# A change to a kernel

A Trainium2 kernel in Tile. Each change is traced through the code before it is run; then its result is given, and at the end why.

## The inputs

From the reference program:

~~~python
kernel_name = 'mk_vit_tower_d2_tok_img256_9cb0e7'
~~~

The reference program's inputs, by name, type and shape:

~~~text
x: float32 [4, 3, 224, 224]
L0_tok_ln1_g: float32 [192]
L0_tok_ln1_b: float32 [192]
L0_tok_W1: float32 [192, 256]
L0_tok_b1: float32 [256]
L0_tok_ln2_g: float32 [256]
L0_tok_ln2_b: float32 [256]
L0_tok_Wp1: float32 [256, 256]
L0_tok_bp1: float32 [256]
L0_tok_lnp_g: float32 [256]
L0_tok_lnp_b: float32 [256]
L0_tok_Wp2: float32 [256, 256]
L0_tok_bp2: float32 [256]
L0_attn_gamma: float32 [256]
L0_attn_beta: float32 [256]
L0_attn_Wq: float32 [256, 256]
L0_attn_Wk: float32 [256, 256]
L0_attn_Wv: float32 [256, 256]
L0_attn_Wg: float32 [256, 256]
L0_attn_bg: float32 [256]
L0_attn_Wo: float32 [256, 256]
L0_attn_bo: float32 [256]
L0_ffn_router_w1: float32 [256, 128]
L0_ffn_router_b1: float32 [128]
L0_ffn_router_w2: float32 [128, 6]
L0_ffn_router_b2: float32 [6]
L0_ffn_expert_w1: float32 [6, 256, 256]
L0_ffn_expert_b1: float32 [6, 256]
L0_ffn_expert_w2: float32 [6, 256, 256]
L0_ffn_expert_b2: float32 [6, 256]
L0_ffn_expert_w3: float32 [6, 256, 256]
L0_ffn_expert_b3: float32 [6, 256]
L1_attn_W_qkv: float32 [256, 768]
L1_attn_b_qkv: float32 [768]
L1_attn_W_out: float32 [256, 256]
L1_attn_b_out: float32 [256]
L1_ffn_sW1: float32 [256, 256]
L1_ffn_sb1: float32 [256]
L1_ffn_sW2: float32 [256, 128]
L1_ffn_sb2: float32 [128]
L1_ffn_sW3: float32 [128, 256]
L1_ffn_sb3: float32 [256]
L1_ffn_eW1: float32 [4, 256, 128]
L1_ffn_eb1: float32 [4, 128]
L1_ffn_eW2: float32 [4, 128, 64]
L1_ffn_eb2: float32 [4, 64]
L1_ffn_eW3: float32 [4, 64, 256]
L1_ffn_eb3: float32 [4, 256]
L1_ffn_gW: float32 [256, 4]
L1_ffn_gb: float32 [4]
~~~

## The kernel

This version passes the check below. Parts that the changes do not touch are left out, as marked.

~~~python
import math
from contextlib import ExitStack
import concourse.bass as bass
import concourse.tile as tile
from concourse import mybir
from concourse.masks import make_identity
from concourse._compat import with_exitstack
F32 = mybir.dt.float32
I32 = mybir.dt.int32
AF = mybir.ActivationFunctionType
ALU = mybir.AluOpType
AX = mybir.AxisListType
P = 128
TT = 112
NI = 4
TPI = 7
NT = NI * TPI
SEQ = TPI * TT
TOK = NI * SEQ
REP = 3
D = 256
PATCH = 8
CH = 3
HP = 28
PD = CH * PATCH * PATCH
KP = PD // 2
GT = 4
GN = GT * TT
HALF = SEQ // 2
E0 = 6
# ... lines 31 to 36 stand in the diff
XROWS = DUMMY + BLK
EW = 6 * D + 4
HEADS = 8
CHEAD = D // HEADS
@with_exitstack
def tile_vit_tower(ctx: ExitStack, tc: tile.TileContext, a: dict, out: bass.AP):
    nc = tc.nc
    const = ctx.enter_context(tc.tile_pool(name="const", bufs=1))
# ... lines 45 to 51 stand in the diff
        return psum.tile([P, 512], F32, tag="ps", name=name)
    turn = [0]
    def copy_out(dst, src):
        turn[0] += 1
        if turn[0] % 2:
            nc.scalar.copy(dst, src)
        else:
            nc.vector.tensor_copy(dst, src)
    def bias_relu(dst, src, bias):
# ... lines 61 to 65 left out
    ident = const.tile([P, P], F32, tag="ident", name="ident")
# ... lines 67 to 71 left out
    ones = const.tile([P, 1], F32, tag="ones", name="ones")
# ... lines 73 to 85 left out
    before = const.tile([TT, TT], F32, tag="before", name="before")
# ... lines 87 to 93 left out
    NQ = QMAX * E0
# ... lines 95 to 102 left out
    blk = const.tile([NQ, NBLK], F32, tag="blk", name="blk")
    for i in range(NBLK):
        nc.vector.memset(blk[:, i : i + 1], float(i))
    shift = const.tile([1, 3, NBLK], F32, tag="shift", name="shift")
    nc.vector.memset(shift, 0.0)
    nc.vector.memset(shift[:, 0, :], float(DUMMY))
    tcol = const.tile([NQ, 4], F32, tag="tcol", name="tcol")
    pt = ps_tile("ptable")
# ... lines 111 to 113 left out
    rows = {}
    plan = []
    def want(key, src, n, width=P):
        rows[key] = sum(k for _, k, _ in plan)
# ... lines 118 to 134 left out
    for src, n, width in plan:
        nc.gpsimd.dma_start(out=stage[r0 : r0 + n, :width], in_=src)
        r0 += n
    cols = const.tile([P, nrows], F32, tag="cols", name="cols")
    def col(key, i=0, n=P):
        return cols[:n, rows[key] + i : rows[key] + i + 1]
    def col2(key):
        return cols[:, rows[key] : rows[key] + 2]
    def spread(pool, key, src, eng=nc.gpsimd):
        n = src.shape[0]
        t = pool.tile([TT, n], F32, tag=key, name=key)
        eng.dma_start(out=t, in_=src.partition_broadcast(TT))
        return t
    def weight(pool, key, src, p=P, eng=nc.sync):
        k, n = src.shape
        t = pool.tile([p, k // p, n], F32, tag=key, name=key)
# ... lines 151 to 160 stand in the diff
    tokp = tok.enter_context(tc.tile_pool(name="tok", bufs=1))
    WID = HP * PATCH
    CY = CH * PATCH
    img = tokp.tile([TT, 32, WID], F32, tag="img", name="img")
    for b in range(NI):
        eng = nc.scalar if b % 2 else nc.sync
        eng.dma_start(
            out=img[b * HP : (b + 1) * HP, :CY, :].rearrange("h (c p) w -> h c (p w)", c=CH),
# ... lines 169 to 176 left out
    dram = ctx.enter_context(tc.tile_pool(name="dram", bufs=1, space=bass.MemoryType.DRAM))
    xrows = dram.tile([XROWS, D], F32, tag="xrows", name="xrows")
    yrows = dram.tile([XROWS, D], F32, tag="yrows", name="yrows")
# ... lines 180 to 210 left out
    def ln_stats(src, n, twice=False):
# ... lines 212 to 227 left out
    def normalised(src, n, twice=False):
# ... lines 229 to 237 left out
            pt = ps_tile("pt")
# ... lines 239 to 243 left out
    def mm_t(n, w, wcols, xT, name, chunks=2):
        pm = ps_tile(name)
# ... lines 246 to 251 left out
    def mm_rows(tiles, xT, w, name, chunks=2):
        pm = ps_tile(name)[:TT].rearrange("p (t d) -> p t d", t=2)
# ... lines 254 to 261 left out
    def halves(tiles):
        return [tiles[i : i + 2] for i in range(0, len(tiles), 2)]
# ... lines 264 to 267 left out
    def turn_patches(k):
        for c in range(2):
            pt = ps_tile("ptp")
            for j in range(GT):
                for g in range(4):
                    nc.tensor.matmul(
                        pt[32 * g : 32 * (g + 1), j * TT : (j + 1) * TT],
                        img[:, :, (k * GT + j) * PATCH + 4 * c + g], ident[:TT, :TT],
                        start=True, stop=True,
                    )
            nc.scalar.copy(
                pT[:, c, :, k * GT : (k + 1) * GT],
# ... lines 280 to 294 stand in the diff
                W1g[:, i, :], W1[:, i, :], gbT[:, i, 0:1], None, ALU.mult
            )
        pw = ps_tile("pbw")[:TT, :D]
        for i in range(2):
            nc.tensor.matmul(pw, bb[:, i, :], W1[:, i, :], start=(i == 0), stop=(i == 1))
        pm = ps_tile("pw1m")[:KP, :D]
        for i in range(2):
            nc.tensor.matmul(
                pm, allones[:KP, :KP], W1g[:, i, :], start=(i == 0), stop=(i == 1)
            )
        nc.vector.tensor_tensor(b1, pw, b1, ALU.add)
        for i in range(2):
# ... lines 307 to 313 stand in the diff
                nc.tensor.matmul(
                    pp[:, i, :], perm[:, half, i].rearrange("p g k -> p (g k)"),
                    W1g[:, half, :], start=(half == 0), stop=(half == 1),
                )
# ... lines 318 to 346 stand in the diff
        nc.vector.tensor_reduce(div4, by4, AX.X, ALU.add)
        by_x = ident[:KP, :KP].rearrange("p (y x c) -> p x c y", x=PATCH, c=CH)
        for half in range(2):
            for i in range(2):
                nc.vector.tensor_copy(
                    perm[:, half, i, :, :CY].rearrange("p g (c y) -> p g c y", c=CH)[
# ... lines 353 to 356 left out
        for k in range(HP // GT):
            if k == 5:
                W1g = first_layer()
# ... lines 360 to 362 left out
        rtok = patch_scales(pst)
# ... lines 364 to 367 left out
    def added(pm_of, dst, bias, stats, scale=None):
# ... lines 369 to 372 left out
        for two in halves(range(GT)):
            pm = pm_of(two)
# ... lines 375 to 400 left out
    def turned_rows(xn, func, g, b):
        xT = tokw.tile([P, 2, GN], F32, tag=f"xT{g}", name=f"xT{g}")
        def put(c, pt):
            nc.scalar.activation(xT[:, c, :], pt, func, scale=col(g, c), bias=col(b, c))
        transposed(xn, GT, put)
        return xT
    second, third = {}, {}
    def tokenize(g):
        if 1 <= g <= len(groups):
            tT = turned_rows(second.pop(g - 1), AF.Identity, "ln2_g", "ln2_b")
        if g >= 2:
# ... lines 412 to 418 stand in the diff
            )
        if 1 <= g <= len(groups):
            y2 = tokw.tile([TT, GT, D], F32, tag="y2", name="y2", bufs=1)
            stats2 = added(
                lambda two: mm_rows(two, lambda c, j: tT[:, c, cut(j, 1)], Wp1, "pwp1"),
# ... lines 424 to 438 left out
    def top2(lg, n, E, w):
        def b(x):
            return x.unsqueeze(2).to_broadcast([TT, n, E])
        def t3(tag, e=E):
            return small.tile([TT, GT, e], F32, tag=f"{tag}{E}", name=tag)[:, :n, :]
        def t2(tag):
            return small.tile([TT, GT], F32, tag=tag, name=tag)[:, :n]
# ... lines 446 to 477 left out
    def centred_weights():
        qkw = Wqkv[:, :, : 2 * D].rearrange("p c (i d) -> p c i d", i=2)
        mean = w1p.tile([P, 2, 2], F32, tag="mean", name="mean")
        nc.vector.tensor_reduce(mean, qkw, AX.X, ALU.add)
        nc.vector.tensor_scalar(mean, mean, 1.0 / D, None, ALU.mult)
        nc.vector.tensor_tensor(
            qkw, qkw, mean.unsqueeze(3).to_broadcast([P, 2, 2, D]), ALU.subtract
        )
        qkb = bqkv[:, : 2 * D].rearrange("p (i d) -> p i d", i=2)
        meanb = w1p.tile([TT, 2], F32, tag="meanb", name="meanb")
        nc.vector.tensor_reduce(meanb, qkb, AX.X, ALU.add)
        nc.vector.tensor_scalar(meanb, meanb, 1.0 / D, None, ALU.mult)
        nc.vector.tensor_tensor(
            qkb, qkb, meanb.unsqueeze(2).to_broadcast([TT, 2, D]), ALU.subtract
        )
    def layer1_weights():
        WvT = w1p.tile([P, 2, D], F32, tag="WvT", name="WvT")
        pt = ps_tile("pwv").rearrange("p (k i) -> p k i", k=2)
# ... lines 496 to 502 left out
        Wvo = w1p.tile([P, 2, D], F32, tag="Wvo", name="Wvo")
        for c in range(2):
# ... lines 505 to 510 left out
            nc.scalar.copy(Wvo[:, c, :], pw)
        bvs = w1p.tile([P, 2, P], F32, tag="bvs", name="bvs")
        for k in range(2):
            nc.vector.tensor_copy(bvs[:, k, :], col("bv", k).to_broadcast([P, P]))
        bvo = w1p.tile([P, D], F32, tag="bvo", name="bvo")
        pw = ps_tile("pbvo")[:, :D]
        for k in range(2):
            nc.tensor.matmul(pw, bvs[:, k, :], Wout[:, k, :], start=(k == 0), stop=(k == 1))
        nc.vector.tensor_copy(bvo, pw)
        bres = bout
# ... lines 521 to 530 stand in the diff
    by_hand = {ENG.DVE, ENG.PE, ENG.Activation}
    qTs, gates, atts, oTs, sums, rows0, turned0, logits0, picked, mixed = ({} for _ in range(10))
    pqs, pgs = {}, {}
    scatters = []
    def q_mm(s, o):
        if s >= NI:
            return
        pqs[s, o] = [
            mm_t(
                HALF, Wq, slice(o * P, (o + 1) * P),
                lambda c: mT[:, c, s * SEQ + i * HALF :][:, :HALF], "pq",
            )
            for i in range(2)
        ]
    def q_copy(s, o):
# ... lines 546 to 552 stand in the diff
        pgs[s, o] = [
            mm_t(
                HALF, Wg, slice(o * P, (o + 1) * P),
                lambda c: mT[:, c, s * SEQ + i * HALF :][:, :HALF], "pg",
            )
            for i in range(2)
        ]
    def gate_act(s, o):
        gate = gates[s, o] = attr.tile([P, SEQ], F32, tag="gate", name="gate")
        for i, pg in enumerate(pgs.pop((s, o))):
            nc.scalar.activation(
                gate[:, i * HALF : (i + 1) * HALF], pg, AF.Tanh, bias=bgh[:, o : o + 1], scale=0.5
            )
    def products(s, o, ts=range(NI)):
        if s >= NI:
            return
# ... lines 569 to 575 stand in the diff
            )
    def weights_of_images(s):
        pl = psum_s.tile([P, 512], F32, tag="pss", name="pl")
        nc.tensor.matmul(
            pl[:, : 2 * NI], headmask, atts[s].rearrange("p o t -> p (o t)"),
            start=True, stop=True,
        )
        plv = pl[:, : 2 * NI].rearrange("p (o t) -> p o t", t=NI)
        w = atts[s] = small.tile([P, 2, NI], F32, tag="att", name="att")
        mx = small.tile([P, 2], F32, tag="mx0", name="mx0")
# ... lines 586 to 593 left out
    def first_value(s, o, n0, n, eng):
        if s not in oTs:
            oTs[s] = attr.tile([P, 2, SEQ], F32, tag="oT", name="oT")
        acc, v, w = oTs[s][:, o, n0 : n0 + n], vT[:, o, n0 : n0 + n], atts[s][:, o, 0:1]
        if eng is nc.scalar:
            nc.scalar.activation(acc, v, AF.Copy, scale=w)
        else:
            nc.vector.tensor_scalar(acc, v, w, None, ALU.mult)
    def values(s, o, n0, n, ts=range(1, NI)):
        acc = oTs[s][:, o, n0 : n0 + n]
        for t in ts:
            nc.vector.scalar_tensor_tensor(
                acc, vT[:, o, t * SEQ + n0 : t * SEQ + n0 + n], atts[s][:, o, t : t + 1], acc,
                ALU.mult, ALU.add,
            )
        if NI - 1 in ts:
            nc.vector.scalar_tensor_tensor(
                acc, gates[s, o][:, n0 : n0 + n], 1.0, acc, ALU.add, ALU.mult
            )
    def attended(s, two):
        if s not in sums:
            sums[s] = [
                small.tile([TT, TPI], F32, tag=tag, name=tag) for tag in ("nm7", "ss7", "r7")
            ]
        nm, ss, r = sums[s]
        pm = mm_rows(two, lambda c, j: oTs[s][:, c, cut(j, 1)], Wo, "pwo")
# ... lines 620 to 631 left out
    def scales_of(u):
        b, j0, n = u
        nm, ss, r = (x[:, j0 : j0 + n] for x in sums[b])
        nc.scalar.activation(r, ss, AF.Sqrt, scale=1.0 / D, bias=eps[:TT])
    def shifts_of(u):
        b, j0, n = u
        nm, ss, r = (x[:, j0 : j0 + n] for x in sums[b])
        nc.vector.reciprocal(r, r)
        nc.vector.tensor_tensor(nm, nm, r, ALU.mult)
    def rows_of_part(u, both=False):
# ... lines 642 to 648 stand in the diff
            if both and j % 2:
                nc.vector.tensor_scalar(dst, src, v, m, ALU.mult, ALU.add)
            else:
                nc.scalar.activation(dst, src, AF.Identity, scale=v, bias=m)
# ... lines 653 to 655 left out
    def turn_part(u, both=False):
        b, j0, n = u
        def put(c, pt):
            dst = xT[:, c, cut(k, m)]
            if both and c:
                nc.vector.tensor_copy(dst, pt)
            else:
                nc.scalar.copy(dst, pt)
        xT = turned0[u] = route.tile([P, 2, SEQ], F32, tag="xT0", name="xT0")
        for k, m in pieces(u):
            transposed(rows0[b][:, j0 + k : j0 + k + m], m, put)
    def router(u):
        xT = turned0[u]
        rT = turned0[u] = route.tile([P, SEQ], F32, tag="rT0", name="rT0")
        for k, m in pieces(u):
            nc.scalar.activation(
                rT[:, cut(k, m)],
                mm_t(m * TT, rw1, slice(0, P), lambda c: xT[:, c, cut(k, m)], "pr"),
                AF.Relu, bias=col("router_b1"),
            )
    def router_logits(u):
        b, j0, n = u
        rT = turned0.pop(u)
        pr = psum_s.tile([P, 512], F32, tag="pss", name="plg")
        for j in range(n):
            nc.tensor.matmul(
                pr[:TT, j * E0 : (j + 1) * E0], rT[:, cut(j, 1)], rw2, start=True, stop=True
            )
        logits0[u] = pr[:TT, : n * E0].rearrange("p (j e) -> p j e", e=E0)
    running = [None]
# ... lines 686 to 727 left out
        running[0] = tiles[:, n, :]
        picked[u] = sel, tiles
        mixed[u] = lg, second
    def count(u):
        b, j0, n = u
        sel, tiles = picked[u]
        pc = psum_s.tile([P, 512], F32, tag="pss", name="pcount")
        out_ = pc[:TT, : n * E0]
        for k in range(2):
            nc.tensor.matmul(
                out_, before, sel[:, k].rearrange("p j e -> p (j e)"), start=(k == 0), stop=False
            )
        nc.tensor.matmul(
            out_, allones, tiles[:, :n, :].rearrange("p j e -> p (j e)"), start=False, stop=True
        )
        picked[u] = sel, out_.rearrange("p (j e) -> p j e", e=E0)
    def send(u):
# ... lines 745 to 752 left out
        place = small.tile([TT, 2, n], F32, tag="place7", name="place7")
        nc.vector.tensor_reduce(place, sel, AX.X, ALU.add)
        nc.vector.tensor_copy(pos[:, :, t0 : t0 + n], place)
        for j in range(n):
            for k in range(2):
                put = nc.gpsimd.indirect_dma_start(
                    out=xrows[:, :],
                    out_offset=bass.IndirectOffsetOnAxis(
                        ap=pos[:, k, t0 + j : t0 + j + 1], axis=0
                    ),
                    in_=rows0[b][:, j0 + j, :], in_offset=None,
# ... lines 764 to 770 stand in the diff
        nc.scalar.activation(second, second, AF.Exp)
    def mix2(u):
        b, j0, n = u
        lg, second = mixed[u]
        z = small.tile([TT, n], F32, tag="z7", name="z7")
        nc.vector.tensor_reduce(z, lg, AX.X, ALU.add)
        nc.vector.reciprocal(z, z)
        nc.vector.scalar_tensor_tensor(second, second, 1.0, z, ALU.subtract, ALU.mult)
        nc.scalar.activation(second, second, AF.Exp)
    def mix3(u):
        b, j0, n = u
        t0 = b * TPI + j0
        lg, second = mixed.pop(u)
        first = wk[:, 0, t0 : t0 + n]
        z = small.tile([TT, n], F32, tag="z7", name="z7")
        nc.vector.tensor_scalar(z, second, 1.0, None, ALU.add)
        nc.vector.reciprocal(first, z)
        nc.vector.tensor_tensor(wk[:, 1, t0 : t0 + n], second, first, ALU.mult)
# ... lines 789 to 801 left out
    def keys_values(g):
        t0 = groups[g][0]
        at = cut(t0, GT)
        def put(c, pt):
# ... lines 806 to 811 left out
        for w, dst in ((Wk, kT), (Wv, vT)):
# ... lines 813 to 821 left out
    with tc.manual_schedule(engines=by_hand):
# ... lines 823 to 826 left out
        for g in range(1, len(groups)):
# ... lines 828 to 831 left out
                    q_copy(0, o)
            t, rest = divmod((g + 1) * GT, TPI)
            if rest < GT and g + 1 < len(groups):
# ... lines 835 to 848 stand in the diff
            gate_act(s, 0)
            if s == 0:
                for o in range(2):
                    products(0, o, [NI - 1])
            else:
                products(s, 1, range(2))
            if u:
                shifts_of(u)
                rows_of_part(u)
# ... lines 858 to 865 stand in the diff
                router(u)
# ... lines 867 to 873 stand in the diff
                mix2(past)
            if u:
                choose(u)
# ... lines 877 to 978 stand in the diff
    eW1 = [weight(fw1, f"eW1_{e}", a["L1_ffn_eW1"][e]) for e in range(E1)]
    eW2 = fw1.tile([P, E1, 64], F32, tag="eW2", name="eW2")
    nc.sync.dma_start(out=eW2, in_=a["L1_ffn_eW2"].rearrange("e k n -> k e n"))
    eW3 = fw1.tile([P, E1 // 2, D], F32, tag="eW3", name="eW3")
    nc.sync.dma_start(out=eW3, in_=a["L1_ffn_eW3"].rearrange("(r i) k n -> (i k) r n", i=2))
    gW = fw1.tile([P, 2, 32], F32, tag="gW", name="gW")
    nc.vector.memset(gW, 0.0)
    nc.sync.dma_start(out=gW[:, :, :E1], in_=a["L1_ffn_gW"].rearrange("(c p) n -> p c n", p=P))
    gb = spread(fw1, "gb", a["L1_ffn_gb"])
    lastb = fw1.tile([P, D], F32, tag="lastb", name="lastb")
    for j in range(GT):
        nc.gpsimd.dma_start(out=lastb[32 * j : 32 * j + E1], in_=a["L1_ffn_eb3"])
        nc.gpsimd.dma_start(
            out=lastb[32 * j + E1 : 32 * j + E1 + 1], in_=a["L1_ffn_sb3"].unsqueeze(0)
        )
# ... lines 994 to 1000 stand in the diff
    xTs, qTs, uks, qks, sums, gs, kvos, stats, ys = ({} for _ in range(9))
    def fetch(u):
        if u >= len(units):
            return
        b, j0, n = units[u]
        y = ys[u] = lina.tile([TT, GT, 2, D], F32, tag="ys", name="ys", bufs=3)
        for j in range(n):
            for k in range(2):
                t = b * TPI + j0 + j
# ... lines 1010 to 1031 left out
    def normalise(u):
# ... lines 1033 to 1041 left out
        for j in range(n):
            nc.vector.tensor_scalar(
                xa[:, j, :D], h[:, t0 + j, :], mv[:, j, 0:1], r[:, j : j + 1],
                ALU.subtract, ALU.mult,
            )
        nc.vector.tensor_tensor(
            h[:, t0 : t0 + n, :], h[:, t0 : t0 + n, :], over(bres, n), ALU.add
        )
    def x_t(u):
# ... lines 1051 to 1159 stand in the diff
            for u, wait in ((0, 4), (1, 3)):
                j = i - 1 - after[u] - wait
                if 0 <= j < units[u][2]:
                    stats_one(u, j)
                elif j == units[u][2]:
                    normalise(u)
# ... lines 1166 to 1174 stand in the diff
        nc.vector.memset(w, 0.0)
        nc.vector.memset(w[:, :, E1 : E1 + 1], 1.0)
    xns, xT1s, wTs, wbs = {}, {}, {}, {}
# ... lines 1178 to 1180 left out
    def turn_rows(g):
        if g < len(groups):
            xT = xT1s[g] = early.tile([P, 2, GN], F32, tag="xT1", name="xT1")
            transposed(xns.pop(g), GT, lambda c, pt: copy_out(xT[:, c, :], pt))
    def gate(g):
        if g >= len(groups):
            return
        xT = xT1s[g]
        pg = psum_s.tile([P, 512], F32, tag="pss", name="pgate")[:, :TT]
# ... lines 1190 to 1197 left out
        pt = psum_s.tile([P, 512], F32, tag="pss", name="pgT1")[:TT, :P]
# ... lines 1199 to 1204 left out
    def weights_out(g):
        if g >= len(groups):
            return
        pt = psum_s.tile([P, 512], F32, tag="pss", name="pws")[:, :TT]
# ... lines 1209 to 1227 left out
    late = [early]
    lin = linear.enter_context(tc.tile_pool(name="lin", bufs=2, reuse_waits="tile"))
    def q_k(u):
        n = units[u][2]
        xT = xTs[u]
# ... lines 1233 to 1284 left out
        qT = qTs[u] = lin.tile([P, 2, GN], F32, tag="lqT", name="lqT", bufs=3)
# ... lines 1286 to 1288 left out
        pn = psum_s.tile([P, 512], F32, tag="pss", name="pn")
# ... lines 1290 to 1313 left out
        pt = ps_tile("pgT").rearrange("p (i c) -> p i c", i=2)
# ... lines 1315 to 1336 left out
        xT, qT, kvo = xTs.pop(u), qTs.pop(u), kvos[b]
        for two in halves(range(n)):
# ... lines 1339 to 1386 left out
    with tc.tile_pool(name="ffn1", bufs=2) as work:
        late[0] = work
# ... lines 1389 to 1469 left out
~~~

## The check

Each version is built for the chip and then run in the instruction-level simulator with its race detector on. The run must end, and the outputs must be finite and agree with the reference within bounds. A version can fail by a data race, a semaphore race, a deadlock, NaN or inf, wrong values, a read of memory that it has not written, or a refusal by the build. The simulator fills memory that was never written with NaN and refuses most reads of bytes that still belong to an earlier tile. Tile gives a tile its slot at its first write; tiles of one tag take their slots in the order in which the code first writes them, while other ready work may be reordered; a deadlock over slots is found when the kernel is built.

## Change 1, to the kernel above

~~~diff
--- before.py
+++ after.py
@@ -31,6 +31,7 @@
 E1 = 4
 BLK = 256
 NBLK = (2 * TOK - E0) // BLK + E0
+NEARLY = -(-(2 * 2 * SEQ - E0 * (BLK - 1)) // BLK)
 QMAX = -(-TOK // BLK)
 CAP = QMAX * BLK
 DUMMY = E0 * CAP
@@ -45,7 +46,7 @@
     res = ctx.enter_context(tc.tile_pool(name="res", bufs=1))
     small = ctx.enter_context(tc.tile_pool(name="small", bufs=3))
     layer0 = ctx.enter_context(ExitStack())
-    wts = layer0.enter_context(tc.tile_pool(name="wts", bufs=1, side="right"))
+    wts = layer0.enter_context(tc.tile_pool(name="wts", bufs=1))
     psum = ctx.enter_context(tc.tile_pool(name="psum", bufs=7, space=bass.MemoryType.PSUM))
     psum_s = ctx.enter_context(tc.tile_pool(name="psum_s", bufs=1, space=bass.MemoryType.PSUM))
     def ps_tile(name):
@@ -151,10 +152,10 @@
         eng.dma_start(out=t, in_=src.rearrange("(c p) n -> p c n", p=p))
         return t
     attention = ctx.enter_context(ExitStack())
-    attw = attention.enter_context(tc.tile_pool(name="attw", bufs=1))
+    attw = attention.enter_context(tc.tile_pool(name="attw", bufs=1, side="right"))
+    vT = attw.tile([P, 2, TOK], F32, tag="vT", name="vT")
     norm = [None]
-    mid = ctx.enter_context(ExitStack())
-    attr = mid.enter_context(tc.tile_pool(name="attr", bufs=2, side="right"))
+    attr = attention.enter_context(tc.tile_pool(name="attr", bufs=2, side="right"))
     front = ctx.enter_context(ExitStack())
     tokw = front.enter_context(tc.tile_pool(name="tokw", bufs=2, side="right"))
     tok = ctx.enter_context(ExitStack())
@@ -280,15 +281,15 @@
                 pt[:, :GN].rearrange("p (w q) -> p q w", w=GT),
             )
     def first_layer():
-        gbT = tokw.tile([KP, 2, 2], F32, tag="gbT", name="gbT", bufs=1)
+        gbT = tokp.tile([KP, 2, 2], F32, tag="gbT", name="gbT")
         pt = ps_tile("pgb")
         for i in range(2):
             nc.tensor.transpose(
                 pt[:KP, 2 * i : 2 * i + 2], ln1[:, i * KP : (i + 1) * KP], ident[:2, :2]
             )
         nc.vector.tensor_copy(gbT.rearrange("p i k -> p (i k)"), pt[:KP, :4])
-        bb = tokw.tile([KP, 2, TT], F32, tag="bb", name="bb", bufs=1)
-        W1g = tokw.tile([KP, 2, D], F32, tag="W1g", name="W1g", bufs=1)
+        bb = tokp.tile([KP, 2, TT], F32, tag="bb", name="bb")
+        W1g = tokp.tile([KP, 2, D], F32, tag="W1g", name="W1g")
         for i in range(2):
             nc.vector.tensor_copy(bb[:, i, :], gbT[:, i, 1:2].to_broadcast([KP, TT]))
             nc.vector.tensor_scalar(
@@ -307,7 +308,7 @@
             nc.vector.scalar_tensor_tensor(
                 W1g[:, i, :], pm, -1.0 / PD, W1g[:, i, :], ALU.mult, ALU.add
             )
-        Wc = tokw.tile([P, 2, D], F32, tag="Wc", name="Wc", bufs=1)
+        Wc = tokp.tile([P, 2, D], F32, tag="Wc", name="Wc")
         pp = ps_tile("pwc").rearrange("p (i d) -> p i d", i=2)
         for i in range(2):
             for half in range(2):
@@ -318,29 +319,29 @@
         nc.vector.tensor_copy(Wc, pp)
         return Wc
     def patch_scales(st):
-        d = tokw.tile([TT, HP], F32, tag="pd", name="pd", bufs=1)
-        v = tokw.tile([TT, HP], F32, tag="pv", name="pv", bufs=1)
+        d = tokp.tile([TT, HP], F32, tag="pd", name="pd")
+        v = tokp.tile([TT, HP], F32, tag="pv", name="pv")
         nc.vector.tensor_tensor(d, st[:, :, 1], st[:, :, 4], ALU.subtract)
         nc.vector.tensor_tensor(v, st[:, :, 2], st[:, :, 5], ALU.add)
         nc.vector.scalar_tensor_tensor(d, d, PD / 4.0, d, ALU.mult, ALU.mult)
         nc.vector.tensor_tensor(v, v, d, ALU.add)
         nc.scalar.activation(v, v, AF.Sqrt, bias=eps[:TT], scale=1.0 / PD)
         nc.vector.reciprocal(v, v)
-        rr = tokw.tile([TT, 4, HP], F32, tag="rr", name="rr", bufs=1)
+        rr = tokp.tile([TT, 4, HP], F32, tag="rr", name="rr")
         nc.vector.tensor_tensor(
             rr, v.unsqueeze(1).to_broadcast([TT, 4, HP]),
             mod4.unsqueeze(2).to_broadcast([TT, 4, HP]), ALU.mult,
         )
         pr = ps_tile("pr1")[:TT, :NT]
         nc.tensor.matmul(pr, rr.rearrange("p b w -> p (b w)"), div4, start=True, stop=True)
-        rtok = tokw.tile([TT, NT], F32, tag="rtok", name="rtok", bufs=1)
+        rtok = tokp.tile([TT, NT], F32, tag="rtok", name="rtok")
         nc.vector.tensor_copy(rtok, pr)
         return rtok
-    mod4 = tokw.tile([TT, 4], F32, tag="mod4", name="mod4", bufs=1)
-    div4 = tokw.tile([TT, NT], F32, tag="div4", name="div4", bufs=1)
+    mod4 = tokp.tile([TT, 4], F32, tag="mod4", name="mod4")
+    div4 = tokp.tile([TT, NT], F32, tag="div4", name="div4")
     by4 = ident[:TT, :TT].rearrange("p (j b) -> p j b", b=4)
-    perm = tokw.tile([KP, 2, 2, 4, 32], F32, tag="perm", name="perm", bufs=1)
-    pst = tokw.tile([TT, HP, 6], F32, tag="pst", name="pst", bufs=1)
+    perm = tokp.tile([KP, 2, 2, 4, 32], F32, tag="perm", name="perm")
+    pst = tokp.tile([TT, HP, 6], F32, tag="pst", name="pst")
     with tc.manual_schedule(engines={mybir.EngineType.DVE, mybir.EngineType.PE}):
         nc.vector.memset(perm, 0.0)
         nc.vector.tensor_reduce(mod4, by4.rearrange("p j b -> p b j"), AX.X, ALU.add)
@@ -412,7 +413,7 @@
             sT = turned_rows(third.pop(g - 2), AF.Silu, "lnp_g", "lnp_b")
         if g < len(groups):
             t0 = groups[g][0]
-            y = tokw.tile([TT, GT, D], F32, tag="y", name="y", bufs=1)
+            y = tokp.tile([TT, GT, D], F32, tag="y", name="y")
             stats = added(
                 lambda two: mm_rows(two, lambda c, j: pTf[:, c, cut(t0 + j, 1)], W1g, "pw1"),
                 y, b1, True, lambda j: rtok[:, t0 + j : t0 + j + 1],
@@ -521,10 +522,13 @@
         nc.vector.tensor_tensor(bres, bout, bvo[:TT], ALU.add)
         return Wvo, bvo, bres
     scale = REP / math.sqrt(CHEAD) / math.sqrt(REP * SEQ)
-    att = attention.enter_context(tc.tile_pool(name="att", bufs=1, reuse_waits="tile"))
-    kT = att.tile([P, 2, TOK], F32, tag="kT", name="kT")
-    mT = att.tile([P, 2, TOK], F32, tag="mT", name="mT")
-    vT = att.tile([P, 2, TOK], F32, tag="vT", name="vT")
+    keys = layer0.enter_context(tc.tile_pool(name="keys", bufs=1, reuse_waits="tile"))
+    kq = keys.tile([P, 2 * TOK + 4 * SEQ], F32, tag="kq", name="kq")
+    kT = kq[:, : 2 * TOK].rearrange("p (c n) -> p c n", c=2)
+    qT2 = kq[:, 2 * TOK :].rearrange("p (s c n) -> p s c n", s=2, c=2)
+    att = ctx.enter_context(ExitStack())
+    attm = att.enter_context(tc.tile_pool(name="attm", bufs=2, reuse_waits="tile"))
+    mT = attm.tile([P, 2, TOK], F32, tag="mT", name="mT", bufs=1)
     bgh = small.tile([P, 2], F32, tag="bgh", name="bgh", bufs=1)
     nc.vector.tensor_scalar(bgh, col2("bg"), 0.5, None, ALU.mult)
     ENG = mybir.EngineType
@@ -546,7 +550,7 @@
         if s >= NI:
             return
         if o == 0:
-            qTs[s] = attr.tile([P, 2, SEQ], F32, tag="qT", name="qT")
+            qTs[s] = qT2[:, s % 2]
         for i, pq in enumerate(pqs.pop((s, o))):
             nc.scalar.copy(qTs[s][:, o, i * HALF : (i + 1) * HALF], pq)
     def gate_mm(s, o):
@@ -569,7 +573,7 @@
         if s not in atts:
             atts[s] = small.tile([P, 2, NI], F32, tag="part", name="part")
         for t in ts:
-            prod = attr.tile([P, SEQ], F32, tag="prod", name="prod")
+            prod = attm.tile([P, SEQ], F32, tag="prod", name="prod")
             nc.vector.scalar_tensor_tensor(
                 prod, qTs[s][:, o, :], 1.0, kT[:, o, t * SEQ : (t + 1) * SEQ],
                 ALU.mult, ALU.mult, accum_out=atts[s][:, o, t : t + 1],
@@ -642,7 +646,7 @@
         b, j0, n = u
         nm, ss, r = sums[b]
         if j0 == 0:
-            rows0[b] = route.tile([TT, TPI, D], F32, tag="xn0", name="xn0", bufs=4)
+            rows0[b] = route.tile([TT, TPI, D], F32, tag="xn0", name="xn0", bufs=3)
         for j in range(j0, j0 + n):
             dst, src = rows0[b][:, j, :], h[:, b * TPI + j, :]
             m, v = nm[:, j : j + 1], r[:, j : j + 1]
@@ -764,7 +768,54 @@
                 )
                 tc.declare_no_dep(put.ins, group="scatter", reason="distinct rows")
                 tc.add_to_no_dep_group("scatter", put.ins)
+                if b >= 2:
+                    tc.declare_no_dep(put.ins, group="early block", reason="distinct rows")
+                    tc.add_to_no_dep_group("late scatter", put.ins)
                 scatters.append(put.ins.name)
+    def rows_in_all():
+        often = small.tile([TT, QMAX, E0], F32, tag="often", name="often", bufs=1)
+        nc.vector.tensor_copy(often, running[0].unsqueeze(1).to_broadcast([TT, QMAX, E0]))
+        pn = psum_s.tile([P, 512], F32, tag="pss", name="ptotal")[:NQ, :1]
+        nc.tensor.matmul(
+            pn, often.rearrange("p q e -> p (q e)"), ones[:TT], start=True, stop=True
+        )
+        return pn
+    def numbered(these):
+        pp = psum_s.tile([P, 512], F32, tag="pss", name="pplace")[:NQ, :1]
+        nc.tensor.matmul(pp, before[:NQ, :NQ], these, start=True, stop=True)
+        place = small.tile([NQ, 1], F32, tag="place", name="place", bufs=1)
+        nc.vector.tensor_copy(place, pp)
+        return place
+    def meta_of(these, place, n):
+        here = small.tile([NQ, NBLK], F32, tag="here", name="here", bufs=1)[:, :n]
+        nc.vector.tensor_scalar(here, blk[:, :n], place, these, ALU.is_equal, ALU.mult)
+        pm = psum_s.tile([P, 512], F32, tag="pss", name="pmeta")
+        for k in range(3):
+            nc.tensor.matmul(
+                pm[:1, k * n : (k + 1) * n], tcol[:, k + 1 : k + 2], here, start=True, stop=True
+            )
+        meta = small.tile([1, 3, n], I32, tag=f"meta{n}", name="meta", bufs=1)
+        nc.vector.tensor_tensor(
+            meta, pm[:1, : 3 * n].rearrange("r (k i) -> r k i", k=3), shift[:, :, :n], ALU.add
+        )
+        return meta
+    metas = {}
+    taken = small.tile([NQ, 1], F32, tag="taken", name="taken", bufs=1)
+    def early_blocks():
+        pn = rows_in_all()
+        full = small.tile([NQ, 1], F32, tag="full", name="full", bufs=1)
+        nc.vector.scalar_tensor_tensor(
+            full, pn, -float(BLK), tcol[:, 0:1], ALU.add, ALU.is_ge
+        )
+        place = numbered(full)
+        nc.vector.tensor_scalar(taken, place, float(NEARLY), full, ALU.is_lt, ALU.mult)
+        metas[0] = meta_of(full, place, NEARLY)
+    def later_blocks():
+        pn = rows_in_all()
+        used = small.tile([NQ, 1], F32, tag="used", name="used", bufs=1)
+        nc.vector.tensor_tensor(used, pn, tcol[:, 0:1], ALU.is_gt)
+        nc.vector.tensor_tensor(used, used, taken, ALU.subtract)
+        metas[1] = meta_of(used, numbered(used), NBLK - NEARLY)
     def mix1(u):
         lg, second = mixed[u]
         nc.scalar.activation(lg, lg, AF.Exp)
@@ -835,14 +886,14 @@
                 for o in range(2):
                     products(0, o, [t - 1])
     front.close()
-    route = mid.enter_context(tc.tile_pool(name="route", bufs=1, side="right", reuse_waits="tile"))
+    route = attention.enter_context(
+        tc.tile_pool(name="route", bufs=1, side="right", reuse_waits="tile")
+    )
     junk = route.tile([TT, D], F32, tag="junk", name="junk")
     with tc.manual_schedule(engines=by_hand):
-        for s in range(NI):
+        for s in range(NI - 1):
             u = (s - 1, 0, TPI) if s else None
             past = (s - 2, 0, TPI) if s >= 2 else None
-            last = s == NI - 1
-            cols_ = [(0, GN), (GN, SEQ - GN)] if last else [(0, SEQ)]
             if u:
                 scales_of(u)
             gate_mm(s, 0)
@@ -858,8 +909,8 @@
                 products(s, 1, range(2, NI))
                 turn_part(u)
             weights_of_images(s)
-            first_value(s, 0, *cols_[0], nc.vector)
-            first_value(s, 1, *cols_[0], nc.scalar)
+            first_value(s, 0, 0, SEQ, nc.vector)
+            first_value(s, 1, 0, SEQ, nc.scalar)
             if past:
                 mix1(past)
             if u:
@@ -867,7 +918,7 @@
                 router_logits(u)
             gate_mm(s, 1)
             gate_act(s, 1)
-            values(s, 0, *cols_[0])
+            values(s, 0, 0, SEQ)
             q_mm(s + 1, 0)
             q_copy(s + 1, 0)
             if past:
@@ -877,102 +928,232 @@
                 count(u)
             q_mm(s + 1, 1)
             q_copy(s + 1, 1)
-            values(s, 1, *cols_[0], range(1, 3))
+            values(s, 1, 0, SEQ, range(1, 3))
             if u:
                 send(u)
             if past:
                 mix3(past)
-            values(s, 1, *cols_[0], range(3, NI))
-            if not last:
-                products(s + 1, 0, range(2))
-                for k, two in enumerate(halves(range(TPI))):
-                    attended(s, two)
-                    if k < 2:
-                        products(s + 1, 0, [2 + k])
-                continue
-            ua, ub = (s, 0, GT), (s, GT, TPI - GT)
-            for o in range(2):
-                first_value(s, o, *cols_[1], nc.scalar)
-            values(s, 0, *cols_[1], range(1, 3))
-            attended(s, [0, 1])
-            values(s, 0, *cols_[1], range(3, NI))
-            attended(s, [2, 3])
-            scales_of(ua)
-            values(s, 1, *cols_[1], range(1, 3))
-            shifts_of(ua)
-            rows_of_part(ua)
-            values(s, 1, *cols_[1], range(3, NI))
-            turn_part(ua)
-            attended(s, [4, 5])
-            attended(s, [6])
-    attention.close()
-    w1p = ctx.enter_context(tc.tile_pool(name="w1p", bufs=1, reuse_waits="tile"))
-    Wqkv = weight(w1p, "Wqkv", a["L1_attn_W_qkv"])
-    Wout = weight(w1p, "Wout", a["L1_attn_W_out"])
-    bqkv = spread(w1p, "bqkv", a["L1_attn_b_qkv"], nc.sync)
-    bout = spread(w1p, "bout", a["L1_attn_b_out"], nc.sync)
-    meta = w1p.tile([1, 3, NBLK], I32, tag="meta", name="meta")
+            values(s, 1, 0, SEQ, range(3, NI))
+            products(s + 1, 0, range(2))
+            for k, two in enumerate(halves(range(TPI))):
+                attended(s, two)
+                if k < 2:
+                    products(s + 1, 0, [2 + k])
+            if s == 2:
+                early_blocks()
+    ewf, work, scattered = [None], [None], len(scatters)
+    own, rowof, inT, hid2, h1s = ({} for _ in range(5))
+    def meta(k, i):
+        return metas[0][0:1, k, i : i + 1] if i < NEARLY else (
+            metas[1][0:1, k, i - NEARLY : i - NEARLY + 1]
+        )
+    def load(i):
+        if i >= NBLK:
+            return
+        row = rowof[i] = nc.sync.value_load(meta(0, i), min_val=0, max_val=DUMMY)
+        x = inT[i] = work[0].tile([P, 2, D], F32, tag="xb", name="xb", bufs=4)
+        get = nc.sync.dma_start(
+            out=x, in_=xrows[bass.ds(row, BLK), :].rearrange("(t p) d -> p t d", p=P)
+        )
+        if i < NEARLY:
+            tc.declare_no_dep(get.ins, group="late scatter", reason="distinct rows")
+            tc.add_to_no_dep_group("early block", get.ins)
+        for name in scatters[: scattered if i < NEARLY else None]:
+            tc.add_manual_dep(
+                get.ins, name,
+                mybir.DependencyInfo(
+                    mybir.DependencyClass.Sync, mybir.DependencyReason.DATA
+                ),
+                reason="rows scattered",
+            )
+    def own_weights(i):
+        if i >= NBLK:
+            return
+        off = nc.vector.value_load(meta(1, i), min_val=0, max_val=(E0 - 1) * EW)
+        w = own[i] = work[0].tile([P, EW], F32, tag="own", name="own")
+        nc.vector.tensor_copy(w, ewf[0][:, bass.ds(off, EW)])
+    def turned(i):
+        if i >= NBLK:
+            return
+        x = inT.pop(i)
+        pt = ps_tile("ptb").rearrange("p (c n) -> p c n", c=2)
+        for c in range(2):
+            for t in range(2):
+                nc.tensor.transpose(
+                    pt[:, c, t * P : (t + 1) * P], x[:, t, c * P : (c + 1) * P], ident
+                )
+        xT = inT[i] = work[0].tile([P, 2, BLK], F32, tag="xTb", name="xTb")
+        nc.scalar.copy(xT, pt)
+    def hidden(i, k):
+        w = own[i]
+        src = inT.pop(i) if k == 0 else h1s.pop(i)
+        wm = w[:, k * 2 * D : (k + 1) * 2 * D].rearrange("p (c n) -> p c n", c=2)
+        dst = work[0].tile([P, 2, BLK], F32, tag=f"hb{k}", name=f"hb{k}")
+        for o in range(2):
+            pm = ps_tile("pb")[:, :BLK]
+            for c in range(2):
+                nc.tensor.matmul(
+                    pm, wm[:, c, o * P : (o + 1) * P], src[:, c, :],
+                    start=(c == 0), stop=(c == 1),
+                )
+            b = w[:, 6 * D + 2 * k + o : 6 * D + 2 * k + o + 1]
+            if o == 0 or i < NEARLY:
+                nc.scalar.activation(dst[:, o, :], pm, AF.Relu, bias=b)
+            else:
+                nc.vector.tensor_scalar(dst[:, o, :], pm, b, 0.0, ALU.add, ALU.max)
+        (hid2 if k else h1s)[i] = dst
+    def rows_back(i):
+        src, w = hid2.pop(i), own.pop(i)
+        wm = w[:, 4 * D : 6 * D].rearrange("p (c n) -> p c n", c=2)
+        pm = ps_tile("pyb").rearrange("p (t d) -> p t d", t=2)
+        for t in range(2):
+            for c in range(2):
+                nc.tensor.matmul(
+                    pm[:, t, :], src[:, c, t * P : (t + 1) * P], wm[:, c, :],
+                    start=(c == 0), stop=(c == 1),
+                )
+        off = nc.vector.value_load(meta(2, i), min_val=0, max_val=(E0 - 1) * D)
+        y = work[0].tile([P, 2, D], F32, tag="yb", name="yb")
+        nc.vector.tensor_tensor(
+            y, pm, eb3[:, bass.ds(off, D)].unsqueeze(1).to_broadcast([P, 2, D]), ALU.add
+        )
+        put = nc.sync.dma_start(
+            out=yrows[bass.ds(rowof.pop(i), BLK), :].rearrange("(t p) d -> p t d", p=P), in_=y
+        )
+        tc.declare_no_dep(put.ins, group="fetched", reason="other rows")
+    s = NI - 1
+    past, u, ua, ub = (s - 2, 0, TPI), (s - 1, 0, TPI), (s, 0, GT), (s, GT, TPI - GT)
+    rest = (GN, SEQ - GN)
     with tc.manual_schedule(engines=by_hand):
+        scales_of(u)
+        gate_mm(s, 0)
+        gate_mm(s, 1)
+        gate_act(s, 0)
+        products(s, 1, range(2))
+        shifts_of(u)
+        rows_of_part(u)
+        products(s, 1, range(2, NI))
+        turn_part(u)
+        gate_act(s, 1)
+    att.close()
+    work[0] = layer0.enter_context(tc.tile_pool(name="blocks", bufs=2, reuse_waits="tile"))
+    ew = keys.tile([P, E0, EW], F32, tag="kq", name="ew")
+    ewf[0] = ew.rearrange("p e n -> p (e n)")
+    for e in range(E0):
+        for i, name in enumerate(("expert_w1", "expert_w2", "expert_w3")):
+            nc.sync.dma_start(
+                out=ew[:, e, i * 2 * D : (i + 1) * 2 * D].rearrange("p (c n) -> p c n", c=2),
+                in_=a[f"L0_ffn_{name}"][e].rearrange("(c p) n -> p c n", p=P),
+            )
+    eb3 = work[0].tile([P, E0 * D], F32, tag="eb3", name="eb3", bufs=1)
+    nc.gpsimd.dma_start(
+        out=eb3, in_=a["L0_ffn_expert_b3"].rearrange("e n -> (e n)").partition_broadcast(P)
+    )
+    with tc.manual_schedule(engines=by_hand | {ENG.SP}):
+        for i in range(4):
+            load(i)
+        weights_of_images(s)
+        first_value(s, 0, 0, GN, nc.vector)
+        first_value(s, 1, 0, GN, nc.scalar)
+        mix1(past)
+        router(u)
+        router_logits(u)
+        values(s, 0, 0, GN)
+        mix2(past)
+        choose(u)
+        count(u)
+        values(s, 1, 0, GN, range(1, 3))
+        send(u)
+        mix3(past)
+        for o in range(2):
+            first_value(s, o, *rest, nc.scalar)
+        values(s, 1, 0, GN, range(3, NI))
+        for i in (0, 1):
+            b = cols[:, rows[f"eb{i + 1}_0"] :][:, : 2 * E0].rearrange("p (e r) -> p e r", r=2)
+            nc.vector.tensor_copy(ew[:, :, 6 * D + 2 * i : 6 * D + 2 * i + 2], b)
+        turned(0)
+        values(s, 0, *rest, range(1, 3))
+        attended(s, [0, 1])
+        values(s, 0, *rest, range(3, NI))
+        attended(s, [2, 3])
+        own_weights(0)
+        scales_of(ua)
+        hidden(0, 0)
+        values(s, 1, *rest, range(1, 3))
+        own_weights(1)
+        turned(1)
+        hidden(0, 1)
+        shifts_of(ua)
+        rows_of_part(ua)
+        values(s, 1, *rest, range(3, NI))
+        hidden(1, 0)
+        rows_back(0)
+        load(4)
+        turn_part(ua)
+        attended(s, [4, 5])
+        attended(s, [6])
+        router(ua)
         scales_of(ub)
-        router(ua)
+        own_weights(2)
+        turned(2)
+        hidden(1, 1)
         shifts_of(ub)
         rows_of_part(ub, both=True)
         router_logits(ua)
         turn_part(ub, both=True)
+        choose(ua)
+        hidden(2, 0)
+        rows_back(1)
+        load(5)
+        count(ua)
         router(ub)
-        choose(ua)
-        count(ua)
+        own_weights(3)
+        turned(3)
+        hidden(2, 1)
         send(ua)
         router_logits(ub)
-        centred_weights()
+        hidden(3, 0)
+        rows_back(2)
+        load(6)
         choose(ub)
+        own_weights(4)
+        turned(4)
+        hidden(3, 1)
         count(ub)
+        hidden(4, 0)
+        rows_back(3)
         send(ub)
-        often = small.tile([TT, QMAX, E0], F32, tag="often", name="often", bufs=1)
-        nc.vector.tensor_copy(often, running[0].unsqueeze(1).to_broadcast([TT, QMAX, E0]))
-        pn = psum_s.tile([P, 512], F32, tag="pss", name="ptotal")
-        nc.tensor.matmul(
-            pn[:NQ, :1], often.rearrange("p q e -> p (q e)"), ones[:TT], start=True, stop=True
-        )
-        used = small.tile([NQ, 1], F32, tag="used", name="used", bufs=1)
-        nc.vector.tensor_tensor(used, pn[:NQ, :1], tcol[:, 0:1], ALU.is_gt)
-        pp = psum_s.tile([P, 512], F32, tag="pss", name="pplace")
-        nc.tensor.matmul(pp[:NQ, :1], before[:NQ, :NQ], used, start=True, stop=True)
-        place = small.tile([NQ, 1], F32, tag="place", name="place", bufs=1)
-        nc.vector.tensor_copy(place, pp[:NQ, :1])
-        here = small.tile([NQ, NBLK], F32, tag="here", name="here", bufs=1)
-        nc.vector.tensor_scalar(here, blk, place, used, ALU.is_equal, ALU.mult)
-        pm = psum_s.tile([P, 512], F32, tag="pss", name="pmeta")
-        for k in range(3):
-            nc.tensor.matmul(
-                pm[:1, k * NBLK : (k + 1) * NBLK], tcol[:, k + 1 : k + 2], here,
-                start=True, stop=True,
-            )
-        nc.vector.tensor_tensor(
-            meta, pm[:1, : 3 * NBLK].rearrange("r (k i) -> r k i", k=3), shift, ALU.add
-        )
-        Wvo, bvo, bres = layer1_weights()
+        own_weights(5)
+        turned(5)
+        hidden(4, 1)
+        later_blocks()
+        hidden(5, 0)
+        rows_back(4)
+        own_weights(6)
+        turned(6)
+        load(7)
+        load(8)
+        hidden(5, 1)
+        hidden(6, 0)
+        rows_back(5)
+        load(9)
+        hidden(6, 1)
         for v in (u, ua, ub):
             mix1(v)
         for v in (u, ua, ub):
             mix2(v)
         for v in (u, ua, ub):
             mix3(v)
-    mid.close()
-    ewp = layer0.enter_context(
-        tc.tile_pool(name="ewp", bufs=1, side="right", reuse_waits="tile")
+    assert NEARLY == 7
+    attention.close()
+    w1p = ctx.enter_context(tc.tile_pool(name="w1p", bufs=1, side="right", reuse_waits="tile"))
+    Wqkv = weight(w1p, "Wqkv", a["L1_attn_W_qkv"])
+    Wout = weight(w1p, "Wout", a["L1_attn_W_out"])
+    bqkv = spread(w1p, "bqkv", a["L1_attn_b_qkv"], nc.sync)
+    bout = spread(w1p, "bout", a["L1_attn_b_out"], nc.sync)
+    fw1 = ctx.enter_context(
+        tc.tile_pool(name="ffn1w", bufs=1, side="right", reuse_waits="tile")
     )
-    ew = ewp.tile([P, E0, EW], F32, tag="ew", name="ew")
-    for e in range(E0):
-        for i, name in enumerate(("expert_w1", "expert_w2", "expert_w3")):
-            nc.sync.dma_start(
-                out=ew[:, e, i * 2 * D : (i + 1) * 2 * D].rearrange("p (c n) -> p c n", c=2),
-                in_=a[f"L0_ffn_{name}"][e].rearrange("(c p) n -> p c n", p=P),
-            )
-    for i in (0, 1):
-        b = cols[:, rows[f"eb{i + 1}_0"] :][:, : 2 * E0].rearrange("p (e r) -> p e r", r=2)
-        nc.vector.tensor_copy(ew[:, :, 6 * D + 2 * i : 6 * D + 2 * i + 2], b)
-    fw1 = ctx.enter_context(tc.tile_pool(name="ffn1w", bufs=1, reuse_waits="tile"))
     sW1 = weight(fw1, "sW1", a["L1_ffn_sW1"])
     sW2 = weight(fw1, "sW2", a["L1_ffn_sW2"])
     sW3 = weight(fw1, "sW3", a["L1_ffn_sW3"])
@@ -994,7 +1175,9 @@
     units = [(b, j0, n) for b in range(NI) for j0, n in ((0, 4), (4, 3))]
     XW = D + 8
     linear = ctx.enter_context(ExitStack())
-    lina = linear.enter_context(tc.tile_pool(name="lina", bufs=2, reuse_waits="tile"))
+    lina = linear.enter_context(
+        tc.tile_pool(name="lina", bufs=2, side="right", reuse_waits="tile")
+    )
     xas = [lina.tile([TT, GT, XW], F32, tag=f"xa{i}", name=f"xa{i}", bufs=1) for i in range(4)]
     for xa in xas:
         nc.gpsimd.memset(xa[:, :, D : D + 2], 1.0)
@@ -1051,109 +1234,28 @@
         n = units[u][2]
         xT = xTs[u] = lina.tile([P, 2, GN], F32, tag="lxT", name="lxT", bufs=4)
         transposed(xas[u % 4], n, lambda c, pt: copy_out(xT[:, c, : n * TT], pt))
-    work = layer0.enter_context(
-        tc.tile_pool(name="blocks", bufs=2, side="right", reuse_waits="tile")
-    )
-    own = {i: work.tile([P, EW], F32, tag="own", name="own") for i in range(2)}
-    eb3 = work.tile([P, E0 * D], F32, tag="eb3", name="eb3", bufs=1)
-    nc.gpsimd.dma_start(
-        out=eb3, in_=a["L0_ffn_expert_b3"].rearrange("e n -> (e n)").partition_broadcast(P)
-    )
-    ewf = ew.rearrange("p e n -> p (e n)")
-    rowof, inT, hid2 = {}, {}, {}
-    def load(i):
-        if i >= NBLK:
-            return
-        row = rowof[i] = nc.sync.value_load(
-            meta[0:1, 0, i : i + 1], min_val=0, max_val=DUMMY
-        )
-        x = inT[i] = work.tile([P, 2, D], F32, tag="xb", name="xb", bufs=4)
-        get = nc.sync.dma_start(
-            out=x, in_=xrows[bass.ds(row, BLK), :].rearrange("(t p) d -> p t d", p=P)
-        )
-        for name in scatters:
-            tc.add_manual_dep(
-                get.ins, name,
-                mybir.DependencyInfo(
-                    mybir.DependencyClass.Sync, mybir.DependencyReason.DATA
-                ),
-                reason="rows scattered",
-            )
-    def turned(i):
-        if i >= NBLK:
-            return
-        off = nc.vector.value_load(
-            meta[0:1, 1, i : i + 1], min_val=0, max_val=(E0 - 1) * EW
-        )
-        if i not in own:
-            own[i] = work.tile([P, EW], F32, tag="own", name="own")
-        w = own[i]
-        nc.vector.tensor_copy(w, ewf[:, bass.ds(off, EW)])
-        x = inT.pop(i)
-        pt = ps_tile("ptb").rearrange("p (c n) -> p c n", c=2)
-        for c in range(2):
-            for t in range(2):
-                nc.tensor.transpose(
-                    pt[:, c, t * P : (t + 1) * P], x[:, t, c * P : (c + 1) * P], ident
-                )
-        xT = inT[i] = work.tile([P, 2, BLK], F32, tag="xTb", name="xTb")
-        nc.scalar.copy(xT, pt)
-    def hidden(i, k, src):
-        w = own[i]
-        wm = w[:, k * 2 * D : (k + 1) * 2 * D].rearrange("p (c n) -> p c n", c=2)
-        dst = work.tile([P, 2, BLK], F32, tag=f"hb{k}", name=f"hb{k}")
-        for o in range(2):
-            pm = ps_tile("pb")[:, :BLK]
-            for c in range(2):
-                nc.tensor.matmul(
-                    pm, wm[:, c, o * P : (o + 1) * P], src[:, c, :],
-                    start=(c == 0), stop=(c == 1),
-                )
-            b = w[:, 6 * D + 2 * k + o : 6 * D + 2 * k + o + 1]
-            if o == 0:
-                nc.scalar.activation(dst[:, o, :], pm, AF.Relu, bias=b)
-            else:
-                nc.vector.tensor_scalar(dst[:, o, :], pm, b, 0.0, ALU.add, ALU.max)
-        return dst
-    def rows_back(i):
-        src, w = hid2.pop(i), own.pop(i)
-        wm = w[:, 4 * D : 6 * D].rearrange("p (c n) -> p c n", c=2)
-        pm = ps_tile("pyb").rearrange("p (t d) -> p t d", t=2)
-        for t in range(2):
-            for c in range(2):
-                nc.tensor.matmul(
-                    pm[:, t, :], src[:, c, t * P : (t + 1) * P], wm[:, c, :],
-                    start=(c == 0), stop=(c == 1),
-                )
-        off = nc.vector.value_load(
-            meta[0:1, 2, i : i + 1], min_val=0, max_val=(E0 - 1) * D
-        )
-        y = work.tile([P, 2, D], F32, tag="yb", name="yb")
-        nc.vector.tensor_tensor(
-            y, pm, eb3[:, bass.ds(off, D)].unsqueeze(1).to_broadcast([P, 2, D]), ALU.add
-        )
-        put = nc.sync.dma_start(
-            out=yrows[bass.ds(rowof.pop(i), BLK), :].rearrange("(t p) d -> p t d", p=P), in_=y
-        )
-        tc.declare_no_dep(put.ins, group="fetched", reason="other rows")
     after = {}
     for u, (b, j0, n) in enumerate(units[:3]):
         last = (b * TPI + j0 + n) * TT
-        after[u] = min(NBLK, E0 * -(-last // BLK)) - 1
+        most = {2: 8, 4: 18}.get(-(-last // BLK), NBLK)
+        after[u] = min(NBLK, NEARLY + most) - 1
     assert after[0] < after[1] < after[2] == NBLK - 1
     with tc.manual_schedule(engines={mybir.EngineType.DVE, mybir.EngineType.SP}):
-        for i in range(3):
-            load(i)
-        turned(0)
-        for i in range(NBLK + 1):
+        own_weights(NEARLY)
+        turned(NEARLY)
+        for i in range(NEARLY, NBLK + 1):
             if i < NBLK:
                 load(i + 3)
-                h1 = hidden(i, 0, inT.pop(i))
-            if i:
-                rows_back(i - 1)
+                hidden(i, 0)
+            rows_back(i - 1)
+            own_weights(i + 1)
             turned(i + 1)
             if i < NBLK:
-                hid2[i] = hidden(i, 1, h1)
+                hidden(i, 1)
+            if i == NEARLY + 1:
+                centred_weights()
+            if i == NEARLY + 3:
+                Wvo, bvo, bres = layer1_weights()
             for u in range(3):
                 if i - 1 == after[u]:
                     fetch(u)
@@ -1166,9 +1268,7 @@
             if i - 1 == after[0] + 10:
                 x_t(0)
     layer0.close()
-    early = ctx.enter_context(
-        tc.tile_pool(name="ffn1a", bufs=2, side="right", reuse_waits="tile")
-    )
+    early = ctx.enter_context(tc.tile_pool(name="ffn1a", bufs=2, reuse_waits="tile"))
     norm[0] = early
     ws = [early.tile([TT, GT, 32], F32, tag=f"ws{i}", name=f"ws{i}", bufs=1) for i in range(2)]
     for w in ws:
~~~

### Trace

1. Hunks in the diff's order.
- NEARLY added.
- `wts` moves to the left side; `attw`, `attr` and `route` go right under `attention`; `vT` goes into `attw`.
- The first-layer tiles and `y` move from `tokw` to `tokp`.
- `kT`, `mT` and `qT` become `kq` (pool `keys`, holding `kT` and `qT2`) plus `mT` and `prod` in `attm`.
- `xn0` goes from 4 bufs to 3.
- Scatters of images 2 and 3 get no-dep groups. New `early_blocks` and `later_blocks` write `metas[0]`, `metas[1]` and `taken`, through PSUM tag `pss`.
- The last image is unrolled and interleaved with expert blocks 0 to 6 (`load`, `own_weights`, `turned`, `hidden`, `rows_back`).
- `ew` reuses tag `kq`.
- `w1p`, `fw1` and `lina` go right.
- `after` is recomputed, the block loop starts at NEARLY, and the layer-1 weight folding moves into it.
- `early` goes left.

2. Constants. SEQ = 784 and TOK = 3136. NBLK = 6266//256 + 6 = 30. NEARLY = ceil((3136 - 1530)/256) = ceil(6.27) = 7, so the assert holds. QMAX = 13, NQ = 78, DUMMY = 19968.

3. Do seven full blocks always exist after images 0 and 1? They place 1568·2 = 3136 rows over six experts. At most 255 rows per expert lie outside full blocks, leaving at least 1606 rows, so at least 7 blocks. `full` tests `pn - 256 >= tcol[:, 0]`, against `pn > tcol[:, 0]` for `used`; this is right if column 0 is q·256. Later rows of an expert go past its running count, so these blocks are final. At `if s == 2`, `choose(u)` and `send(u)` have run for image 1, so `running[0]` covers two images.

4. Metadata. `meta_of(..., 7)` writes 21 columns and the later one 3·23 = 69; `shift[:, :, :n]` and `blk[:, :n]` fit. `used - taken` leaves at most 23 blocks. Each `pss` tile (`ptotal`, `pplace`, `pmeta`) is read before the next is first written, which suits bufs=1.

5. Does an early load outrun its scatters? `scattered = len(scatters)` is taken after the loop over s = 0..2, which sent images 0 and 1: 7·2·2 = 28 entries. `load(i)` for i < 7 gets a Sync dependency on each. `load(7)` follows `send(ub)`, so its slice `[:None]` names all 56. The late scatters overlap early gets in time but touch distinct rows by step 3. Closed by `scatters[: scattered if i < NEARLY else None]`.

6. Is `kq` free for `ew`? 9408 floats are 37632 B; `ew` needs 6·1540·4 = 36960 B. The last reader of `kT` and `qT2` is `products(s, 1, range(2, NI))`, written before `att.close()`. After that `vT`, `gates` and `atts` are used, not `kT` or `qT2`. The slot's release covers the DMAs.

7. Slots of `blocks`. `xb` has 4: loads 0..3 fill them, `load(4)` follows `turned(0)`, `load(5)` follows `turned(1)`, `load(7)` reuses block 3's slot, `load(9)` block 5's, and `load(10)` at i = 7 block 6's, already turned. `own` has 2: `own_weights(2)` follows `rows_back(0)`, `own_weights(7)` follows `rows_back(5)`, and `own_weights(8)` follows `rows_back(6)` at i = 7. On SP, put 0 precedes load 4, put 1 precedes load 5, and each put waits on earlier DVE work. No cycle appears. The bias columns of `ew` are copied before `own_weights(0)`.

8. `xn0` with 3 bufs: `rows0[3]` takes image 0's slot, whose readers (the turn and the scatters) were all issued earlier. No cycle.

9. Are the `after` values safe? Numbering is q-major. Unit 0 ends at token 448, so it needs q < 2: 12 blocks. The fewest early ones among them is 4 (two experts with 1568 each, or one 1568 and two mid-sized), leaving 8, so `2: 8` is right. Unit 1 needs q < 4: 24 blocks, at least 6 of them taken early (4 capped from a 1568 expert plus 2), leaving 18. So `after` = {14, 24, 29}; the assert holds. No fetch precedes its rows.

10. Do the steps keyed on `after` still fit in the loop? Its bound is `range(NEARLY, NBLK + 1)`, last trip i = 30. Unchanged code: `for u, wait in ((0, 4), (1, 3))`, `j = i - 1 - after[u] - wait`, with `normalise(u)` at `j == units[u][2]`.
- Unit 0, n = 4: i = 19..22 give the stats, i = 23 `normalise(0)`, and `x_t(0)` comes at i - 1 = 24, i = 25. Good.
- Unit 1, n = 3, before the change: after = 23, j = i - 27, stats at i = 27, 28, 29 and `normalise(1)` at i = 30, exactly the last trip.
- Unit 1 now: after = 24, j = i - 28. i = 28 gives j = 0, i = 29 gives j = 1, i = 30 gives j = 2. j = 3 needs i = 31, which the loop never reaches.

So this loop never calls `normalise(1)`.

11. Does anything make up for it? Right after the loop body the code shows only `x_t(0)`, `layer0.close()` and `early`. The later linear stage is left out, and the diff does not change it. In the passing kernel unit 1 was already normalised there; a second unconditional call would have been a fault. So the unchanged later code should not supply it.

12. Consequence. `normalise(1)` writes `xa[:, j, :D]`, presumably `xas[1]`, and adds `bres` to `h`. In the printed part `xas[1]` otherwise gets only `nc.gpsimd.memset(xa[:, :, D : D + 2], 1.0)`. `x_t(1)` then transposes `xas[1]` through `transposed(xas[u % 4], n, ...)`, reading 256 columns that this tile never wrote. `lina` sits on the right, where `attw`, `attr` and `route` lay, so those bytes probably belong to earlier tiles; the simulator refuses most reads of such bytes. Bytes never touched would give NaN instead.

13. Remaining places. `centred_weights()` at i = 8 and `layer1_weights()` at i = 10 come before `normalise(0)` at 23 needs `bres`. Right-side pools nest: `route` opens after `front.close()`, and `w1p` after `attention.close()`. Where `tok` closes relative to `tokenize`, which now allocates `y` from `tokp`, is left out, and a full space total cannot be formed.

14. Weighing. The early-block scheme holds up in counts, orders and slots. The certain fault is the shifted `after[1]`, which pushes `normalise(1)` past the loop on every schedule. Expected first failure: a read of `xas[1]` data that was never written for that tile. NaN is the nearer alternative, and wrong values through the missing `bres` come behind it.

Verdict before the run: it reads memory that it has not written, or goes out of bounds (chance of passing: 9 in 100).

### Result

The version read memory that it had not written, or went out of bounds.

~~~text
RuntimeError: Attempt to read data for sbuf tensor xa1_3397 (id: 386) accessed memory that's potentially conflicting with
  - xn0_2744 (line 649, id: 303)
~~~

## Trying a fix

Step 10 found this fault. The refused read is of `xa1_3397` (id 386), `xas[1]`, which `normalise(1)` should have filled; its bytes still belong to `xn0_2744` (id 303). The repair must bring j = 3 to i = 30, so unit 1 waits two trips, not three.

~~~diff
--- before.py
+++ after.py
@@ -1260,5 +1260,5 @@
                 if i - 1 == after[u]:
                     fetch(u)
-            for u, wait in ((0, 4), (1, 3)):
+            for u, wait in ((0, 4), (1, 2)):
                 j = i - 1 - after[u] - wait
                 if 0 <= j < units[u][2]:
~~~

With a wait of 2, j is i - 27: the statistics come at 27, 28 and 29 and `normalise(1)` at 30, the last trip. `fetch(1)` still comes at 25, behind blocks 0 to 24, so no order turns round. Unit 0 is untouched. The remaining risk is a second fault, in the left-out later stage or a race, that the refused read hid; it leaves passing likely. Chance of passing: 77 in 100.

The patched version passed the check.

The patched version passed in the simulator; it was not run on a chip. The patch cures the fault: `normalise(1)` is called again. "The repair must bring j = 3 to i = 30" is too strong: a longer loop with `rows_back` guarded would be another way, untried. What it gives up is one trip between `fetch(1)` and its first `stats_one`: two instead of three. Unit 0's steps end at i = 25 and need no mending.

## Why change 1 failed

The rule comes from the simulator: it refuses most reads of bytes that still belong to an earlier tile. What protected these lines before the change was arithmetic alone: 23 + 1 + 3 + 3 = 30, exactly the last trip, with no trip to spare. The message does not name the instruction that made the refused read. On a chip the values would be wrong too (inferred, not run): the code leaves stale rows in unit 1's `xa` and omits the `bres` addition to `h`.

The trace in hindsight. The forecast before the first run was right, and step 10 decided it. The numbers recounted match: NBLK 30, NEARLY 7, 28 and 56 scatters, 37632 and 36960 B, `after` = {14, 24, 29}. Step 11 rested on left-out lines, that no later code normalises unit 1; the refused read and the pass of the patched version bear it out. Step 12's guess that the bytes belong to earlier tiles is settled by the message; which instruction made the refused read is not. The doubts about where `tok` closes and about the space total are settled for this build, which reached the simulator.

To carry over. When a change moves the trip offsets of work scheduled by equality inside a fixed loop, recompute the trip of every last step, such as `j == units[u][2]`, and compare it with the loop's final index.
